# Sharing the last layer-2 bias and ReLU between the Scalar and Vector engines, with a new semaphore into layer 3

A Trainium2 kernel in raw Bass, reviewed for correctness before it was run.

## The reference

~~~python
import numpy as np
import jax
import jax.numpy as jnp
def _softmax(x, axis=-1):
    return jax.nn.softmax(x, axis=axis)
def _gelu(x):
    return jax.nn.gelu(x, approximate=True)
def _silu(x):
    return jax.nn.silu(x)
def _sigmoid(x):
    return jax.nn.sigmoid(x)
def _layernorm(x, axis=-1, eps=1e-05):
    m = jnp.mean(x, axis=axis, keepdims=True)
    v = jnp.var(x, axis=axis, keepdims=True)
    return (x - m) / jnp.sqrt(v + eps)
def _scatter_add(tgt, idx, src, axis=0):
    return tgt.at[idx].add(src)
def _segment_sum(src, seg, n):
    return jax.ops.segment_sum(src, seg, n)
kernel_name = 'mk_dlrm_tower_d1_rec_r8_ed173d'
def setup_inputs(seed: int=0):
    np.random.seed(seed)
    _w = jnp.asarray
    def _rec_inputs():
        import jax
        import jax.numpy as jnp
        _tk = jax.random.key(seed)
        dense_ctx = jax.random.normal(jax.random.fold_in(_tk, 190), (512, 16), jnp.float32)
        ids = jnp.stack([jax.random.randint(jax.random.fold_in(_tk, 200 + f), (512,), 0, v, jnp.int32) for f, v in enumerate([12500, 1000, 12500, 1000, 12500, 1000, 1250, 12500, 1250, 1000, 1250, 125000, 12500, 1250, 125000, 12500, 12500, 1000, 1250, 1000, 12500, 1000, 12500, 1000, 1000, 1250, 12500, 1250, 1250, 1000, 125000, 125000, 12500, 12500, 1250, 125000, 125000, 1250, 1000, 1250])], axis=1)
        tbl_0 = 0.05 * jax.random.normal(jax.random.fold_in(_tk, 500 + 0), (12500, 32), jnp.float32)
        tbl_1 = 0.05 * jax.random.normal(jax.random.fold_in(_tk, 500 + 1), (1000, 32), jnp.float32)
        tbl_2 = 0.05 * jax.random.normal(jax.random.fold_in(_tk, 500 + 2), (12500, 32), jnp.float32)
        tbl_3 = 0.05 * jax.random.normal(jax.random.fold_in(_tk, 500 + 3), (1000, 32), jnp.float32)
        tbl_4 = 0.05 * jax.random.normal(jax.random.fold_in(_tk, 500 + 4), (12500, 32), jnp.float32)
        tbl_5 = 0.05 * jax.random.normal(jax.random.fold_in(_tk, 500 + 5), (1000, 32), jnp.float32)
        tbl_6 = 0.05 * jax.random.normal(jax.random.fold_in(_tk, 500 + 6), (1250, 32), jnp.float32)
        tbl_7 = 0.05 * jax.random.normal(jax.random.fold_in(_tk, 500 + 7), (12500, 32), jnp.float32)
        tbl_8 = 0.05 * jax.random.normal(jax.random.fold_in(_tk, 500 + 8), (1250, 32), jnp.float32)
        tbl_9 = 0.05 * jax.random.normal(jax.random.fold_in(_tk, 500 + 9), (1000, 32), jnp.float32)
        tbl_10 = 0.05 * jax.random.normal(jax.random.fold_in(_tk, 500 + 10), (1250, 32), jnp.float32)
        tbl_11 = 0.05 * jax.random.normal(jax.random.fold_in(_tk, 500 + 11), (125000, 32), jnp.float32)
        tbl_12 = 0.05 * jax.random.normal(jax.random.fold_in(_tk, 500 + 12), (12500, 32), jnp.float32)
        tbl_13 = 0.05 * jax.random.normal(jax.random.fold_in(_tk, 500 + 13), (1250, 32), jnp.float32)
        tbl_14 = 0.05 * jax.random.normal(jax.random.fold_in(_tk, 500 + 14), (125000, 32), jnp.float32)
        tbl_15 = 0.05 * jax.random.normal(jax.random.fold_in(_tk, 500 + 15), (12500, 32), jnp.float32)
        tbl_16 = 0.05 * jax.random.normal(jax.random.fold_in(_tk, 500 + 16), (12500, 32), jnp.float32)
        tbl_17 = 0.05 * jax.random.normal(jax.random.fold_in(_tk, 500 + 17), (1000, 32), jnp.float32)
        tbl_18 = 0.05 * jax.random.normal(jax.random.fold_in(_tk, 500 + 18), (1250, 32), jnp.float32)
        tbl_19 = 0.05 * jax.random.normal(jax.random.fold_in(_tk, 500 + 19), (1000, 32), jnp.float32)
        tbl_20 = 0.05 * jax.random.normal(jax.random.fold_in(_tk, 500 + 20), (12500, 32), jnp.float32)
        tbl_21 = 0.05 * jax.random.normal(jax.random.fold_in(_tk, 500 + 21), (1000, 32), jnp.float32)
        tbl_22 = 0.05 * jax.random.normal(jax.random.fold_in(_tk, 500 + 22), (12500, 32), jnp.float32)
        tbl_23 = 0.05 * jax.random.normal(jax.random.fold_in(_tk, 500 + 23), (1000, 32), jnp.float32)
        tbl_24 = 0.05 * jax.random.normal(jax.random.fold_in(_tk, 500 + 24), (1000, 32), jnp.float32)
        tbl_25 = 0.05 * jax.random.normal(jax.random.fold_in(_tk, 500 + 25), (1250, 32), jnp.float32)
        tbl_26 = 0.05 * jax.random.normal(jax.random.fold_in(_tk, 500 + 26), (12500, 32), jnp.float32)
        tbl_27 = 0.05 * jax.random.normal(jax.random.fold_in(_tk, 500 + 27), (1250, 32), jnp.float32)
        tbl_28 = 0.05 * jax.random.normal(jax.random.fold_in(_tk, 500 + 28), (1250, 32), jnp.float32)
        tbl_29 = 0.05 * jax.random.normal(jax.random.fold_in(_tk, 500 + 29), (1000, 32), jnp.float32)
        tbl_30 = 0.05 * jax.random.normal(jax.random.fold_in(_tk, 500 + 30), (125000, 32), jnp.float32)
        tbl_31 = 0.05 * jax.random.normal(jax.random.fold_in(_tk, 500 + 31), (125000, 32), jnp.float32)
        tbl_32 = 0.05 * jax.random.normal(jax.random.fold_in(_tk, 500 + 32), (12500, 32), jnp.float32)
        tbl_33 = 0.05 * jax.random.normal(jax.random.fold_in(_tk, 500 + 33), (12500, 32), jnp.float32)
        tbl_34 = 0.05 * jax.random.normal(jax.random.fold_in(_tk, 500 + 34), (1250, 32), jnp.float32)
        tbl_35 = 0.05 * jax.random.normal(jax.random.fold_in(_tk, 500 + 35), (125000, 32), jnp.float32)
        tbl_36 = 0.05 * jax.random.normal(jax.random.fold_in(_tk, 500 + 36), (125000, 32), jnp.float32)
        tbl_37 = 0.05 * jax.random.normal(jax.random.fold_in(_tk, 500 + 37), (1250, 32), jnp.float32)
        tbl_38 = 0.05 * jax.random.normal(jax.random.fold_in(_tk, 500 + 38), (1000, 32), jnp.float32)
        tbl_39 = 0.05 * jax.random.normal(jax.random.fold_in(_tk, 500 + 39), (1250, 32), jnp.float32)
        _rk = jax.random.fold_in(_tk, 7)
        W_top1 = 0.0354441 * jax.random.normal(jax.random.fold_in(_tk, 801), (796, 512), jnp.float32)
        W_top2 = 0.0441942 * jax.random.normal(jax.random.fold_in(_tk, 802), (512, 256), jnp.float32)
        W_top3 = 0.0625 * jax.random.normal(jax.random.fold_in(_tk, 803), (256, 1), jnp.float32)
        b_top1 = jnp.zeros((512,), jnp.float32)
        b_top2 = jnp.zeros((256,), jnp.float32)
        return (dense_ctx, ids, tbl_0, tbl_1, tbl_2, tbl_3, tbl_4, tbl_5, tbl_6, tbl_7, tbl_8, tbl_9, tbl_10, tbl_11, tbl_12, tbl_13, tbl_14, tbl_15, tbl_16, tbl_17, tbl_18, tbl_19, tbl_20, tbl_21, tbl_22, tbl_23, tbl_24, tbl_25, tbl_26, tbl_27, tbl_28, tbl_29, tbl_30, tbl_31, tbl_32, tbl_33, tbl_34, tbl_35, tbl_36, tbl_37, tbl_38, tbl_39, W_top1, b_top1, W_top2, b_top2, W_top3)
    dense_ctx, ids, tbl_0, tbl_1, tbl_2, tbl_3, tbl_4, tbl_5, tbl_6, tbl_7, tbl_8, tbl_9, tbl_10, tbl_11, tbl_12, tbl_13, tbl_14, tbl_15, tbl_16, tbl_17, tbl_18, tbl_19, tbl_20, tbl_21, tbl_22, tbl_23, tbl_24, tbl_25, tbl_26, tbl_27, tbl_28, tbl_29, tbl_30, tbl_31, tbl_32, tbl_33, tbl_34, tbl_35, tbl_36, tbl_37, tbl_38, tbl_39, W_top1, b_top1, W_top2, b_top2, W_top3 = _rec_inputs()
    def _L0_rec_setup():
        import jax, jax.numpy as jnp
        import numpy as np
        NUM_FIELDS = 40
        EMBED_DIM = 32
        BATCH = 512
        NUM_PAIRS = NUM_FIELDS * (NUM_FIELDS - 1) // 2
        key = jax.random.key(seed)
        k1, k2 = jax.random.split(key)
        inputs = jax.random.normal(k1, (BATCH, NUM_FIELDS, EMBED_DIM), dtype=jnp.float32)
        std = (2.0 / (EMBED_DIM + EMBED_DIM)) ** 0.5
        bilinear_matrices = jax.random.normal(k2, (NUM_PAIRS, EMBED_DIM, EMBED_DIM), dtype=jnp.float32) * std
        return {'inputs': inputs, 'bilinear_matrices': bilinear_matrices}
    _L0_rec_all = _L0_rec_setup()
    _L0_rec_in = {k: v for k, v in _L0_rec_all.items() if k in ('bilinear_matrices',)}
    del _L0_rec_all
    return {'dense_ctx': dense_ctx, 'ids': ids, 'tbl_0': tbl_0, 'tbl_1': tbl_1, 'tbl_2': tbl_2, 'tbl_3': tbl_3, 'tbl_4': tbl_4, 'tbl_5': tbl_5, 'tbl_6': tbl_6, 'tbl_7': tbl_7, 'tbl_8': tbl_8, 'tbl_9': tbl_9, 'tbl_10': tbl_10, 'tbl_11': tbl_11, 'tbl_12': tbl_12, 'tbl_13': tbl_13, 'tbl_14': tbl_14, 'tbl_15': tbl_15, 'tbl_16': tbl_16, 'tbl_17': tbl_17, 'tbl_18': tbl_18, 'tbl_19': tbl_19, 'tbl_20': tbl_20, 'tbl_21': tbl_21, 'tbl_22': tbl_22, 'tbl_23': tbl_23, 'tbl_24': tbl_24, 'tbl_25': tbl_25, 'tbl_26': tbl_26, 'tbl_27': tbl_27, 'tbl_28': tbl_28, 'tbl_29': tbl_29, 'tbl_30': tbl_30, 'tbl_31': tbl_31, 'tbl_32': tbl_32, 'tbl_33': tbl_33, 'tbl_34': tbl_34, 'tbl_35': tbl_35, 'tbl_36': tbl_36, 'tbl_37': tbl_37, 'tbl_38': tbl_38, 'tbl_39': tbl_39, 'W_top1': W_top1, 'b_top1': b_top1, 'W_top2': W_top2, 'b_top2': b_top2, 'W_top3': W_top3, 'L0_rec_bilinear_matrices': _L0_rec_in['bilinear_matrices']}
def reference(dense_ctx, ids, tbl_0, tbl_1, tbl_2, tbl_3, tbl_4, tbl_5, tbl_6, tbl_7, tbl_8, tbl_9, tbl_10, tbl_11, tbl_12, tbl_13, tbl_14, tbl_15, tbl_16, tbl_17, tbl_18, tbl_19, tbl_20, tbl_21, tbl_22, tbl_23, tbl_24, tbl_25, tbl_26, tbl_27, tbl_28, tbl_29, tbl_30, tbl_31, tbl_32, tbl_33, tbl_34, tbl_35, tbl_36, tbl_37, tbl_38, tbl_39, W_top1, b_top1, W_top2, b_top2, W_top3, L0_rec_bilinear_matrices):
    import jax
    import jax.numpy as jnp
    def _L0_rec_ref(inputs, bilinear_matrices):
        import jax, jax.numpy as jnp
        import numpy as np
        NUM_FIELDS = 40
        EMBED_DIM = 32
        BATCH = 512
        NUM_PAIRS = NUM_FIELDS * (NUM_FIELDS - 1) // 2
        num_fields = inputs.shape[1]
        iidx, jidx = jnp.triu_indices(num_fields, k=1)
        xi = inputs[:, iidx, :]
        xj = inputs[:, jidx, :]
        out = jnp.einsum('bpd,pde,bpe->bp', xi, bilinear_matrices, xj)
        return out
    e = jnp.stack([tbl_0[ids[:, 0]], tbl_1[ids[:, 1]], tbl_2[ids[:, 2]], tbl_3[ids[:, 3]], tbl_4[ids[:, 4]], tbl_5[ids[:, 5]], tbl_6[ids[:, 6]], tbl_7[ids[:, 7]], tbl_8[ids[:, 8]], tbl_9[ids[:, 9]], tbl_10[ids[:, 10]], tbl_11[ids[:, 11]], tbl_12[ids[:, 12]], tbl_13[ids[:, 13]], tbl_14[ids[:, 14]], tbl_15[ids[:, 15]], tbl_16[ids[:, 16]], tbl_17[ids[:, 17]], tbl_18[ids[:, 18]], tbl_19[ids[:, 19]], tbl_20[ids[:, 20]], tbl_21[ids[:, 21]], tbl_22[ids[:, 22]], tbl_23[ids[:, 23]], tbl_24[ids[:, 24]], tbl_25[ids[:, 25]], tbl_26[ids[:, 26]], tbl_27[ids[:, 27]], tbl_28[ids[:, 28]], tbl_29[ids[:, 29]], tbl_30[ids[:, 30]], tbl_31[ids[:, 31]], tbl_32[ids[:, 32]], tbl_33[ids[:, 33]], tbl_34[ids[:, 34]], tbl_35[ids[:, 35]], tbl_36[ids[:, 36]], tbl_37[ids[:, 37]], tbl_38[ids[:, 38]], tbl_39[ids[:, 39]]], axis=1)
    z = _L0_rec_ref(e, L0_rec_bilinear_matrices)
    z = z.reshape(z.shape[0], -1)
    h = jnp.concatenate([z, dense_ctx], axis=1)
    h = jnp.maximum(h @ W_top1 + b_top1, 0.0)
    h = jnp.maximum(h @ W_top2 + b_top2, 0.0)
    y = h @ W_top3
    return y
_drawn_inputs = setup_inputs
def setup_inputs(seed=0):
    import zlib
    import numpy as np
    out = dict(_drawn_inputs(seed))
    spreads = {'b_top1': (0.0, 0.1), 'b_top2': (0.0, 0.1)}
    factors = {'tbl_0': 3.545,
     'tbl_1': 3.496,
     'tbl_2': 3.452,
     'tbl_3': 2.998,
     'tbl_4': 3.186,
     'tbl_5': 3.057,
     'tbl_6': 3.445,
     'tbl_7': 3.457,
     'tbl_8': 2.914,
     'tbl_9': 3.097,
     'tbl_10': 3.108,
     'tbl_11': 3.366,
     'tbl_12': 2.848,
     'tbl_13': 3.184,
     'tbl_14': 3.05,
     'tbl_15': 3.273,
     'tbl_16': 3.224,
     'tbl_17': 3.118,
     'tbl_18': 3.545,
     'tbl_19': 3.353,
     'tbl_20': 2.893,
     'tbl_21': 3.4,
     'tbl_22': 3.086,
     'tbl_23': 3.026,
     'tbl_24': 3.35,
     'tbl_25': 3.405,
     'tbl_26': 3.024,
     'tbl_27': 3.334,
     'tbl_28': 3.02,
     'tbl_29': 3.127,
     'tbl_30': 3.025,
     'tbl_31': 2.921,
     'tbl_32': 3.287,
     'tbl_33': 3.074,
     'tbl_34': 3.175,
     'tbl_35': 3.076,
     'tbl_36': 3.409,
     'tbl_37': 3.197,
     'tbl_38': 3.402,
     'tbl_39': 3.211}
    for name, (base, spread) in spreads.items():
        noise = np.random.default_rng([zlib.crc32(name.encode()), seed]).standard_normal(out[name].shape)
        drawn = base * np.exp(spread * noise) if base else spread * noise
        out[name] = jnp.asarray(drawn.astype(out[name].dtype))
    for name, factor in factors.items():
        out[name] = (out[name] * factor).astype(out[name].dtype)
    return out
~~~

## The kernel before

This version passed the check below.

~~~python
from contextlib import ExitStack
import numpy as np
import concourse.bass as bass
from concourse import mybir
F32 = mybir.dt.float32
I32 = mybir.dt.int32
I16 = mybir.dt.int16
U16 = mybir.dt.uint16
U8 = mybir.dt.uint8
BF16 = mybir.dt.bfloat16
ALU = mybir.AluOpType
ACT = mybir.ActivationFunctionType
P = 128
BATCH, FIELDS, DIM, DENSE = 512, 40, 32, 16
BT = BATCH // P
G = P // DIM
GROUPS = FIELDS // G
COUPLES = GROUPS // 2
SPLIT = (5, 0)
UNITS = GROUPS * GROUPS // 2 - 1
PER_BLOCK = DIM // G
BLOCKS = -(-UNITS // PER_BLOCK)
FIRST_UNITS = UNITS - (BLOCKS - 1) * PER_BLOCK
N1, N2 = 512, 256
M1, M2 = N1 // P, N2 // P
FIELD = [
    [1, 3, 5, 9], [17, 19, 21, 23], [0, 2, 4, 7], [6, 8, 10, 13], [12, 15, 16, 20],
    [18, 25, 27, 28], [22, 26, 32, 33], [11, 14, 30, 31], [35, 36, 24, 29], [38, 34, 37, 39],
]
HOT_POS = [0, 1, 3, 5]
HOT_ROWS = [8, 8, 10, 10]
HOTS = len(HOT_POS)
MAX_ROWS = max(HOT_ROWS)
ROUND = [(o, r) for o in range(HOTS) for r in range(HOT_ROWS[o])]
GATHER_POS = [t for t in range(GROUPS) if t not in HOT_POS]
GATHERS = len(GATHER_POS)
CHUNKS = BATCH // DIM
PICKED_FIRST = {2: (5, 4)}
UNIT = []
for c in range(COUPLES):
    UNIT += [(t, u) for t in PICKED_FIRST.get(c, (2 * c, 2 * c + 1)) for u in range(2 * c) if (t, u) != SPLIT]
    UNIT += [(2 * c, 2 * c), (2 * c + 1, 2 * c + 1)]
FREE_ROW = [1, 0, 1, 2, 3]
STARS = [
    [None, "a0 a2 a3 b0", "a0 a3 b0 b1", "a0 b0 b1 b2", "a0 b1 b2 b3", "a0 a1 b2 b3", "a0 a1 a2 b3", "a0 a1 a2 a3"],
    ["a1 a2 a3 b0", None, "a1 a3 b0 b1", "a1 b0 b1 b2", "a1 b1 b2 b3", "a0 a1 b2 b3", "a0 a1 a2 b3", "a0 a1 a2 a3"],
    ["a1 a2 a3 b0", "a2 a3 b0 b1", None, "a2 b0 b1 b2", "a2 b1 b2 b3", "a0 a2 b2 b3", "a0 a1 a2 b3", "a0 a1 a2 a3"],
    ["a3 b0 b1 b2", "a0 a3 b0 b1", "a0 a1 a3 b0", None, "a3 b1 b2 b3", "a2 a3 b2 b3", "a1 a2 a3 b3", "a0 a1 a2 a3"],
]
MIX_RING = 2
def leaves(g, s):
    star = STARS[FREE_ROW[g // 2]][G * (g % 2) + s]
    return star and [(g - g % 2 + "ab".index(v[0]), int(v[1])) for v in star.split()]
def mix_row(g, s):
    free = FREE_ROW[g // 2]
    return s - (s > free) if g % 2 == 0 else s
def mix_slot(g, s):
    return GROUPS + 3 * (g % (2 * MIX_RING)) + mix_row(g, s)
def partner(t, u, s):
    if t != u:
        return t
    if t % 2 == 0 and s == FREE_ROW[t // 2]:
        return SPLIT[0] if t > 0 else t
    if t % 2 == 1 and s == G - 1:
        return t ^ 1
    return mix_slot(t, s)
def moving(t, u, s):
    return SPLIT[1] if t == u and 0 < t and t % 2 == 0 and s == FREE_ROW[t // 2] else u
def place(t, u, s):
    return s ^ int(partner(t, u, s & ~1) > partner(t, u, s | 1))
def mix_pieces(g):
    pieces = []
    for s in range(G):
        if leaves(g, s) is None or (g % 2 == 1 and s == G - 1):
            continue
        for jj, (source, q) in enumerate(leaves(g, s)):
            if jj > 0 and pieces[-1][2] == source and pieces[-1][3] + pieces[-1][4] == q:
                pieces[-1][4] += 1
            else:
                pieces.append([mix_slot(g, s), jj, source, q, 1])
    return pieces
HEAD_AFTER = 2
REST_AFTER = 4
MATS_EARLY = 4
W1_EARLY = 5
Y_SLOTS = 3
PROD_UNITS = 4
LAG = 2
WARM = 14
HOT_RING = 6
UPPER_LEAD = 2
BY_SCALAR = {14: 0, 33: 1}
ONES_RING = 2
EARLY_UNIT = {31: 0, 34: 1, 36: 2}
LATE_SUMS = {2: [], **{k: [k - 3] for k in range(3, 10)}, 10: [7, 8]}
PIECE_RING = 2
HOT_BANK = [(0, 1), (2, 3), (4, 5), (6, 7)]
MAT_CHUNKS = [2, 2, 4, 4, 6, 6, 8, 8, 9]
MAT0 = [sum(MAT_CHUNKS[:c]) for c in range(len(MAT_CHUNKS) + 1)]
SEL_COLS = DIM - G
L1_HALF = BATCH // 2
L1_STEP = [(b, m) for b in range(1, BLOCKS - 1) for m in range(M1)]
LATE_SLOT = [(2 * UNITS - 3 + n) % Y_SLOTS for n in range(Y_SLOTS)]
LATE_BANK = [2 * LATE_SLOT[1], 2 * LATE_SLOT[1] + 1, 2 * LATE_SLOT[0], 2 * LATE_SLOT[0] + 1]
L2_BANK = [2 * LATE_SLOT[2], 2 * LATE_SLOT[2] + 1]
QUARTERS = 4
TURN_STEPS = [17, 23, 31, 39]
AFTER = {
    "l1": sorted([*(k for k in range(11, UNITS) if k - 1 not in TURN_STEPS), *TURN_STEPS, 45, 48]),
    "turn": [1, 10, 17, 23, 31, 39],
}
def place_of(k):
    if k < FIRST_UNITS:
        return 0, k
    b, r = divmod(k - FIRST_UNITS, PER_BLOCK)
    return b + 1, r
def last_unit(b):
    return FIRST_UNITS + b * PER_BLOCK - 1
def schedule():
    steps = []
    for k in range(UNITS + LAG):
        if k < UNITS:
            steps.append(("unit", k))
        for summed in LATE_SUMS.get(k, [k - LAG] if k >= LAG else []):
            steps.append(("sum", summed))
            b, r = place_of(summed)
            if summed == last_unit(b):
                steps.append(("z", b))
        steps += [("l1", n) for n, after in enumerate(AFTER["l1"]) if after == k]
    return steps
def picked(o):
    return sum(HOT_ROWS[:o + 1])
def first_round(o):
    return sum(HOT_ROWS[:o])
def bass_dlrm_tower(nc, ids, rows, hot_ids, numbers, negatives, hot_tables, dense, mats, w1, b1, w2, b2, w3, select, out):
    steps = schedule()
    def x_there(engine, t):
        if t in HOT_POS:
            engine.wait_ge(x_out, 2 * HOT_POS.index(t) + 2)
        else:
            engine.wait_ge(turned, GATHER_POS.index(t) + 1)
    vector_rounds = [j for j in range(len(ROUND)) if j not in BY_SCALAR]
    scalar_rounds = [j for j in range(len(ROUND)) if j in BY_SCALAR]
    with ExitStack() as ctx:
        def sb(name, shape, dt=F32):
            return ctx.enter_context(nc.sbuf_tensor(name, shape, dt))
        def ps(name, shape, dt=F32):
            return ctx.enter_context(nc.psum_tensor(name, shape, dt))
        def sem(name):
            return ctx.enter_context(nc.semaphore(name))
        ids_sb = sb("ids_sb", [P, 2, GATHERS * CHUNKS], I32)
        row = sb("row", [P, GATHERS * CHUNKS], I32)
        x_rows = sb("x_rows", [P, GATHERS, CHUNKS, DIM])
        xt = sb("xt", [P, GROUPS + 3 * 2 * MIX_RING, BATCH])
        m_sb = sb("m_sb", [P, UNITS, P])
        prod = sb("prod", [P, PROD_UNITS, G, BATCH])
        z_t = sb("z_t", [P, BLOCKS, BATCH])
        y = sb("y", [P, P])
        w2_sb = sb("w2_sb", [P, M1, N2])
        w3_sb = sb("w3_sb", [P, M2, DIM])
        b1_sb = sb("b1_sb", [P, M1])
        b2_sb = sb("b2_sb", [P, M2])
        sel = sb("sel", [P, SEL_COLS + DIM])
        hot_id = sb("hot_id", [P, HOTS, G * BATCH], I16)
        number = sb("number", [P, HOTS, MAX_ROWS])
        negative = sb("negative", [P, len(BY_SCALAR) + 1])
        hot = sb("hot", [P, HOT_RING, G, BATCH], BF16)
        table = sb("table", [P, HOTS, G, MAX_ROWS * DIM])
        plane = sb("plane", [P, PIECE_RING, 2, G, MAX_ROWS * DIM], BF16)
        layer_cols = hot_id[:].rearrange("p o c -> p (o c)").bitcast(F32)
        h1 = layer_cols[:, 0:M1 * BATCH].rearrange("p (m b) -> p m b", m=M1)
        h2 = layer_cols[:, M1 * BATCH:(M1 + M2) * BATCH].rearrange("p (c b) -> p c b", c=M2)
        weight_cols = table[:].rearrange("p o f c -> p (o f c)")
        w1_sb = weight_cols[:, 0:BLOCKS * N1].rearrange("p (b n) -> p b n", b=BLOCKS)
        hot_cols = hot[:].rearrange("p n f c -> p (n f c)").bitcast(F32)
        plane_cols = plane[:].rearrange("p n s f c -> p (n s f c)").bitcast(F32)
        row_cols = x_rows[:].rearrange("p g c d -> p (g c d)")
        part_sb = [None, None, hot_cols[:, 0:M1 * BATCH], hot_cols[:, M1 * BATCH:2 * M1 * BATCH], plane_cols[:, 0:M1 * BATCH],
                   row_cols[:, 0:M1 * BATCH]]
        part_free = [None, None, None, None, None, 4]
        def ones(j):
            if j in BY_SCALAR:
                n = 2 * (scalar_rounds.index(j) % ONES_RING)
                return z_t[:, 1 + n:3 + n, :].rearrange("p b c -> p (b c)").bitcast(BF16).rearrange(
                    "p (f c) -> p f c", f=G)
            return hot[:, vector_rounds.index(j) % HOT_RING, :, :]
        def upper(words):
            return words.bitcast(BF16).rearrange("p f (c two) -> p f c two", two=2)[:, :, :, 1]
        def low_byte(words, n):
            return words.bitcast(U8).rearrange("p f (c four) -> p f c four", four=4)[:, :, :, n]
        def halves(words, dt):
            return words.bitcast(dt).rearrange("p (b two) -> p b two", two=2)
        y_ps = ps("y_ps", [P, 2 * Y_SLOTS, BATCH])
        z_ps = ps("z_ps", [P, BATCH])
        t_ps = ps("t_ps", [P, BATCH])
        def hot_bank(o, which):
            n = HOT_BANK[o][which]
            return y_ps[:, n, :] if n < 2 * Y_SLOTS else (z_ps[:] if n == 2 * Y_SLOTS else t_ps[:])
        ids_in = sem("ids_in")
        cleared = sem("cleared")
        ones_half = sem("ones_half")
        ones_done = sem("ones_done")
        row_done = sem("row_done")
        number_in = sem("number_in")
        negative_in = sem("negative_in")
        hot_id_in = [sem(f"hot_id_in{o}") for o in range(HOTS)]
        table_in = [sem(f"table_in{o}") for o in range(HOTS)]
        sel_in = sem("sel_in")
        w1_in = sem("w1_in")
        w1_rest_in = sem("w1_rest_in")
        head_in = sem("head_in")
        w2_in = sem("w2_in")
        gathered = [sem(f"gathered{g}") for g in range(GATHERS)]
        mats_in = [sem(f"mats_in{c}") for c in range(len(MAT_CHUNKS))]
        plane_done = [sem(f"plane_done{o}") for o in range(HOTS)]
        hot_done = sem("hot_done")
        hot_used = sem("hot_used")
        turned = sem("turned")
        mixed = [sem(f"mixed{g}") for g in range(GROUPS)]
        part_done = sem("part_done")
        joined = sem("joined")
        x_out = sem("x_out")
        t_out = sem("t_out")
        y_done = sem("y_done")
        prod_done = sem("prod_done")
        sum_done = sem("sum_done")
        z_out = sem("z_out")
        spread = sem("spread")
        z_last = sem("z_last")
        l1_done = sem("l1_done")
        l1_added = sem("l1_added")
        l1_out = sem("l1_out")
        l2_done = sem("l2_done")
        l2_out = sem("l2_out")
        l3_done = sem("l3_done")
        y_out = sem("y_out")
        stored = sem("stored")
        block = ctx.enter_context(nc.Block())
        @block.gpsimd
        def _(pool):
            pool.wait_ge(ids_in, 16)
            nc.gpsimd.tensor_tensor(row[:], ids_sb[:, 0, :], ids_sb[:, 1, :], ALU.add).then_inc(row_done, 1)
            pool.wait_ge(row_done, 1)
            for g in range(GATHERS):
                for c in range(CHUNKS):
                    n = g * CHUNKS + c
                    pool.indirect_dma_start(out=x_rows[:, g, c, :], out_offset=None, in_=rows,
                                            in_offset=bass.IndirectOffsetOnAxis(ap=row[:, n:n + 1], axis=0)
                                            ).then_inc(gathered[g], 16)
            for n, (b, m) in enumerate(L1_STEP):
                if b > 1:
                    pool.wait_ge(t_out, n + 1)
                    if b > 2:
                        pool.wait_ge(joined, L1_STEP.index((b - 1, m)) - M1 + 1)
                    nc.gpsimd.tensor_tensor(h1[:, m, :], part_sb[b][:, m * BATCH:(m + 1) * BATCH], h1[:, m, :],
                                            ALU.add).then_inc(joined, 1)
        @block.sync
        def _(sp):
            def load_mats(c):
                sp.dma_start(m_sb[:, MAT0[c]:MAT0[c + 1], :], mats[:, MAT0[c]:MAT0[c + 1], :]).then_inc(mats_in[c], 16)
            def load_hot_ids(o):
                sp.dma_start(hot_id[:, o, :], hot_ids[:, o, :]).then_inc(hot_id_in[o], 16)
            def load_tables(o):
                cols = slice(0, HOT_ROWS[o] * DIM)
                sp.dma_start(table[:, o, :, cols], hot_tables[:, o, :, cols]).then_inc(table_in[o], 16)
            sp.dma_start(ids_sb[:], ids).then_inc(ids_in, 16)
            load_hot_ids(0)
            load_tables(0)
            load_hot_ids(1)
            load_tables(1)
            load_hot_ids(2)
            load_tables(2)
            load_hot_ids(3)
            load_tables(3)
            for c in range(MATS_EARLY):
                load_mats(c)
            sp.dma_start(b1_sb[:], b1).then_inc(head_in, 16)
            sp.dma_start(b2_sb[:], b2).then_inc(head_in, 16)
            sp.dma_start(w3_sb[:], w3).then_inc(head_in, 16)
            for g in range(GROUPS):
                if g == HEAD_AFTER:
                    sp.dma_start(w1_sb[:, 0:W1_EARLY, :], w1[:, 0:W1_EARLY, :]).then_inc(w1_in, 16)
                if g == REST_AFTER:
                    for c in range(MATS_EARLY, len(MAT_CHUNKS)):
                        load_mats(c)
                    sp.wait_ge(hot_used, len(ROUND))
                    sp.dma_start(w1_sb[:, W1_EARLY:, :], w1[:, W1_EARLY:, :]).then_inc(w1_rest_in, 16)
                    sp.dma_start(w2_sb[:], w2).then_inc(w2_in, 16)
                if g >= 2 * MIX_RING:
                    sp.wait_ge(prod_done, 2 * UNIT.index((g - 2 * MIX_RING, g - 2 * MIX_RING)) + 2)
                x_there(sp, g)
                x_there(sp, g ^ 1)
                for slot, jj, source, q, n in mix_pieces(g):
                    sp.dma_start(xt[jj * DIM:(jj + n) * DIM, slot, :],
                                 xt[q * DIM:(q + n) * DIM, source, :]).then_inc(mixed[g], 16)
            sp.wait_ge(y_out, 1)
            sp.dma_start(out.rearrange("(q b) o -> q (b o)", q=QUARTERS), y[0:P:DIM, :]).then_inc(stored, 16)
            sp.wait_ge(stored, 16)
        @block.scalar
        def _(act):
            act.dma_start(number[:], numbers).then_inc(number_in, 16)
            act.dma_start(negative[:], negatives).then_inc(negative_in, 16)
            act.dma_start(sel[:], select).then_inc(sel_in, 16)
            def make_planes(o):
                pieces = 2 if o == 0 else 1
                n = HOT_ROWS[o] * DIM // pieces
                act.wait_ge(table_in[o], 16)
                if o >= PIECE_RING:
                    act.wait_ge(hot_used, picked(o - PIECE_RING))
                for piece in range(pieces):
                    cols = slice(piece * n, (piece + 1) * n)
                    for byte in (1, 0):
                        nc.scalar.activation(plane[:, o % PIECE_RING, byte, :, cols], low_byte(table[:, o, :, :], byte)[:, :, cols],
                                             ACT.Copy, scale=256.0 if byte else 1.0).then_inc(plane_done[o], 1)
            def make_ones(j):
                o, r = ROUND[j]
                n = scalar_rounds.index(j)
                act.wait_ge(hot_id_in[o], 16)
                act.wait_ge(negative_in, 16)
                columns = ones(j).rearrange("p f b -> p (f b)")
                nc.scalar.activation(columns, hot_id[:, o, :], ACT.Abs, bias=negative[:, n:n + 1]).then_inc(ones_half, 1)
                act.wait_ge(ones_half, n + 1)
                nc.scalar.activation(columns, columns, ACT.Relu, bias=negative[:, len(BY_SCALAR):],
                                     scale=-1.0).then_inc(ones_done, 1)
            def rebuild(o):
                words = xt[:, HOT_POS[o], :]
                act.wait_ge(hot_used, picked(o) - UPPER_LEAD)
                nc.scalar.activation(halves(words, BF16)[:, :, 1], hot_bank(o, 0), ACT.Copy).then_inc(x_out, 1)
                act.wait_ge(hot_used, picked(o))
                nc.scalar.activation(halves(words, U16)[:, :, 0], hot_bank(o, 1), ACT.Copy).then_inc(x_out, 1)
            make_planes(0)
            make_planes(1)
            make_ones(scalar_rounds[0])
            rebuild(0)
            make_planes(2)
            rebuild(1)
            make_planes(3)
            make_ones(scalar_rounds[1])
            rebuild(2)
            rebuild(3)
            for what, k in steps:
                if what == "l1" and k % 2 == 1:
                    b, m = L1_STEP[k // 2]
                    act.wait_ge(part_done, k // 2 + 1)
                    if b == 1:
                        if m == 0:
                            act.wait_ge(head_in, 16 * 3)
                        nc.scalar.activation(h1[:, m, :], t_ps[:], ACT.Identity, bias=b1_sb[:, m:m + 1]).then_inc(t_out, 1)
                    else:
                        if m == 0 and part_free[b]:
                            act.wait_ge(turned, part_free[b])
                        nc.scalar.activation(part_sb[b][:, m * BATCH:(m + 1) * BATCH], t_ps[:], ACT.Copy).then_inc(t_out, 1)
                if what == "z" and k < BLOCKS - 1:
                    act.wait_ge(sum_done, last_unit(k) + 1)
                    nc.scalar.activation(z_t[:, k, :], z_ps[:], ACT.Copy).then_inc(z_out, 1)
                    if k == 0:
                        act.wait_ge(z_out, 1)
                        for q in range(G):
                            for s in range(G):
                                if s != q:
                                    act.dma_start(z_t[q * DIM + s * G:q * DIM + (s + 1) * G, 0, :],
                                                  z_t[s * DIM + s * G:s * DIM + (s + 1) * G, 0, :]).then_inc(spread, 16)
                            act.dma_start(z_t[q * DIM + DENSE:(q + 1) * DIM, 0, :], dense).then_inc(spread, 16)
            for m in range(M1):
                act.wait_ge(l1_added, m + 1)
                nc.scalar.activation(h1[:, m, :], h1[:, m, :], ACT.Relu).then_inc(l1_out, 1)
            for c in range(M2):
                act.wait_ge(l2_done, c + 1)
                nc.scalar.activation(h2[:, c, :], y_ps[:, L2_BANK[c], :], ACT.Relu,
                                     bias=b2_sb[:, c:c + 1]).then_inc(l2_out, 1)
            act.wait_ge(l3_done, 1)
            nc.scalar.activation(y[:], t_ps[:, 0:P], ACT.Copy).then_inc(y_out, 1)
        @block.vector
        def _(dve):
            nc.vector.memset(prod[:, 0, 0, :], 0.0).then_inc(cleared, 1)
            dve.wait_ge(number_in, 16)
            for k in range(len(ROUND)):
                o, r = ROUND[k]
                if r == 0:
                    dve.wait_ge(hot_id_in[o], 16)
                if k not in BY_SCALAR:
                    n = vector_rounds.index(k)
                    if n >= HOT_RING:
                        dve.wait_ge(hot_used, vector_rounds[n - HOT_RING] + 1)
                    nc.vector.tensor_scalar(ones(k).rearrange("p f b -> p (f b)"), hot_id[:, o, :],
                                            number[:, o, r:r + 1], None, ALU.is_equal).then_inc(hot_done, 1)
            for k in range(UNITS):
                for g in [g for g, before in enumerate(AFTER["turn"]) if before == k]:
                    t = GATHER_POS[g]
                    dve.wait_ge(gathered[g], 16 * CHUNKS)
                    nc.vector.transpose(xt[:, t, :], x_rows[:, g, :, :].rearrange("p c d -> p (c d)")).then_inc(turned, 1)
                t, u = UNIT[k]
                if u != t and all(v == w or v != t for v, w in UNIT[:k]):
                    x_there(dve, t)
                if u == t:
                    dve.wait_ge(mixed[t], 16 * len(mix_pieces(t)))
                    x_there(dve, t ^ 1)
                    if t % 2 == 0 and t > 0:
                        x_there(dve, SPLIT[0])
                    pairs = [sorted(partner(t, u, s) for s in (2 * half, 2 * half + 1)) for half in range(2)]
                    partners = [xt[:, low:high + 1:high - low, :] for low, high in pairs]
                else:
                    partners = [xt[:, t, :].unsqueeze(1).to_broadcast([P, 2, BATCH])] * 2
                for half in range(2):
                    slot = (2 * k + half) % Y_SLOTS
                    dve.wait_ge(y_done, 2 * k + half + 1)
                    if half == 0 and k >= PROD_UNITS:
                        dve.wait_ge(sum_done, k - PROD_UNITS + 1)
                    nc.vector.tensor_tensor(prod[:, k % PROD_UNITS, 2 * half:2 * half + 2, :],
                                            y_ps[:, 2 * slot:2 * slot + 2, :], partners[half],
                                            ALU.mult).then_inc(prod_done, 1)
            dve.wait_ge(sum_done, UNITS)
            nc.vector.tensor_copy(z_t[:, BLOCKS - 1, :], z_ps[:]).then_inc(z_last, 1)
            for m in range(M1):
                dve.wait_ge(joined, L1_STEP.index((BLOCKS - 2, m)) - M1 + 1)
                dve.wait_ge(l1_done, m + 1)
                nc.vector.tensor_tensor(h1[:, m, :], y_ps[:, LATE_BANK[m], :], h1[:, m, :], ALU.add).then_inc(l1_added, 1)
        @block.tensor
        def _(pe):
            chunks_seen = 0
            def by_columns(bank, weights, columns, start, stop):
                for q in range(G):
                    last = nc.tensor.matmul(bank[q * DIM:(q + 1) * DIM, :], weights[:, q * DIM:(q + 1) * DIM], columns,
                                            start=start, stop=stop, skip_group_check=True)
                return last
            def first_block():
                pe.wait_ge(spread, 16 * G * G)
                for m in range(M1):
                    rows = slice(m * DIM, (m + 1) * DIM)
                    nc.tensor.matmul(y_ps[:, LATE_BANK[m], :], w1_sb[rows, 0, m * P:(m + 1) * P], z_t[rows, 0, :],
                                     start=True, stop=False, skip_group_check=True)
            def first_steps(k):
                nonlocal chunks_seen
                t, u = UNIT[k]
                if MAT0[chunks_seen] <= k:
                    pe.wait_ge(mats_in[chunks_seen], 16)
                    chunks_seen += 1
                if all(w != u for _, w in UNIT[:k]):
                    x_there(pe, u)
                for s in range(G):
                    half = 2 * k + s // 2
                    slot = half % Y_SLOTS
                    if s % 2 == 0 and half >= Y_SLOTS:
                        pe.wait_ge(prod_done, half - Y_SLOTS + 1)
                    elif s % 2 == 0:
                        pe.wait_ge(x_out, 2 * half + 2)
                    rows = slice(s * DIM, (s + 1) * DIM)
                    last = nc.tensor.matmul(y_ps[:, 2 * slot + place(t, u, s) % 2, :], m_sb[rows, k, :], xt[rows, moving(t, u, s), :],
                                            start=True, stop=True)
                    if s % 2 == 1:
                        last.then_inc(y_done, 1)
            pe.wait_ge(cleared, 1)
            zeros = prod[:, 0, 0, :].bitcast(BF16)
            for _ in range(WARM):
                nc.tensor.matmul(y_ps[:, 0, :], zeros[:, BATCH:BATCH + P], zeros[:, 0:BATCH], start=True, stop=True)
            def pick(j, piece, bank, first, last):
                o, r = ROUND[j]
                for f in range(G):
                    done = nc.tensor.matmul(bank[f * DIM:(f + 1) * DIM, :], piece[:, f, r * DIM:(r + 1) * DIM], ones(j)[:, f, :],
                                            start=first, stop=last, skip_group_check=True)
                return done
            for j in range(len(ROUND) + UPPER_LEAD):
                if j in EARLY_UNIT:
                    first_steps(EARLY_UNIT[j])
                if j < len(ROUND):
                    o, r = ROUND[j]
                    if j in BY_SCALAR:
                        pe.wait_ge(ones_done, scalar_rounds.index(j) + 1)
                    else:
                        pe.wait_ge(hot_done, vector_rounds.index(j) + 1)
                    if r == 0:
                        pe.wait_ge(table_in[o], 16)
                    pick(j, upper(table[:, o, :, :]), hot_bank(o, 0), r == 0, r == HOT_ROWS[o] - 1)
                if j >= UPPER_LEAD:
                    o, r = ROUND[j - UPPER_LEAD]
                    if r == 0:
                        pe.wait_ge(plane_done[o], 2)
                    if o == 0 and r == HOT_ROWS[0] // 2:
                        pe.wait_ge(plane_done[o], 4)
                    pick(j - UPPER_LEAD, plane[:, o % PIECE_RING, 1, :, :], hot_bank(o, 1), r == 0, False)
                    pick(j - UPPER_LEAD, plane[:, o % PIECE_RING, 0, :, :], hot_bank(o, 1), False,
                         r == HOT_ROWS[o] - 1).then_inc(hot_used, 1)
            for what, k in steps:
                if what == "l1":
                    n, half = divmod(k, 2)
                    b, m = L1_STEP[n]
                    if half == 0:
                        if n == 0:
                            pe.wait_ge(w1_in, 16)
                            pe.wait_ge(x_out, 2 * HOTS)
                        else:
                            pe.wait_ge(t_out, n)
                        if (b, m) == (W1_EARLY, 0):
                            pe.wait_ge(w1_rest_in, 16)
                        pe.wait_ge(z_out, b + 1)
                    part = slice(half * L1_HALF, (half + 1) * L1_HALF)
                    last = by_columns(t_ps[:, part], w1_sb[:, b, m * P:(m + 1) * P], z_t[:, b, part], True, True)
                    if half == 1:
                        last.then_inc(part_done, 1)
                if what == "unit":
                    if k not in EARLY_UNIT.values():
                        first_steps(k)
                if what == "sum":
                    b, r = place_of(k)
                    first = r == 0
                    if k == 0:
                        pe.wait_ge(sel_in, 16)
                        pe.wait_ge(x_out, 2 * HOTS)
                    if r == 0 and b >= 1:
                        pe.wait_ge(z_out, b)
                    pe.wait_ge(prod_done, 2 * k + 2)
                    for s in range(G):
                        spot = s if b == 0 else r
                        window = sel[:, SEL_COLS - G * spot:SEL_COLS - G * spot + DIM]
                        last = nc.tensor.matmul(z_ps[s * DIM:(s + 1) * DIM, :], window, prod[:, k % PROD_UNITS, place(*UNIT[k], s), :],
                                                start=first, stop=(k == last_unit(b)), skip_group_check=True)
                    last.then_inc(sum_done, 1)
            first_block()
            pe.wait_ge(z_last, 1)
            for m in range(M1):
                by_columns(y_ps[:, LATE_BANK[m], :], w1_sb[:, BLOCKS - 1, m * P:(m + 1) * P],
                           z_t[:, BLOCKS - 1, :], False, True).then_inc(l1_done, 1)
            pe.wait_ge(w2_in, 16)
            for m in range(M1):
                pe.wait_ge(l1_out, m + 1)
                for c in range(M2):
                    last = by_columns(y_ps[:, L2_BANK[c], :], w2_sb[:, m, c * P:(c + 1) * P], h1[:, m, :],
                                      m == 0, m == M1 - 1)
                    if m == M1 - 1:
                        last.then_inc(l2_done, 1)
            pe.wait_ge(t_out, len(L1_STEP))
            for c in range(M2):
                pe.wait_ge(l2_out, c + 1)
                for q in range(QUARTERS):
                    last = nc.tensor.matmul(t_ps[q * DIM:(q + 1) * DIM, 0:P], w3_sb[:, c, :], h2[:, c, q * P:(q + 1) * P],
                                            start=(c == 0), stop=(c == M2 - 1), skip_group_check=True)
            last.then_inc(l3_done, 1)
def pair_index(i, j):
    return i * FIELDS - i * (i + 1) // 2 + j - i - 1
def kernel(**inputs):
    import concourse.bacc as bacc
    from concourse.bass_utils import run_bass_kernel_spmd
    a = {k: np.asarray(v) for k, v in inputs.items()}
    pairs = a["L0_rec_bilinear_matrices"]
    w_top1 = a["W_top1"]
    mats = np.zeros((G, DIM, UNITS, G, DIM), pairs.dtype)
    w1 = np.zeros((BLOCKS, P, N1), w_top1.dtype)
    for k, (t, u) in enumerate(UNIT):
        b, r = place_of(k)
        for s in range(G):
            v, row = moving(t, u, s), partner(t, u, s)
            if t != u or v != u:
                ends = [(row, jj) for jj in range(G)]
            else:
                ends = leaves(t, s) or []
            for jj, (w, q) in enumerate(ends):
                i, j = FIELD[v][s], FIELD[w][q]
                mats[s, :, k, jj, :] = pairs[pair_index(i, j)] if i < j else pairs[pair_index(j, i)].T
                if b == 0:
                    w1[0, G * s + jj::DIM] = w_top1[pair_index(min(i, j), max(i, j))]
                else:
                    w1[b, DIM * s + G * r + jj] = w_top1[pair_index(min(i, j), max(i, j))]
    for q in range(DENSE):
        w1[0, DENSE + q::DIM] = w_top1[FIELDS * (FIELDS - 1) // 2 + q]
    w3 = np.zeros((P, M2, DIM), a["W_top3"].dtype)
    w3[:, :, 0] = a["W_top3"].reshape(M2, P).T
    select = np.zeros((P, SEL_COLS + DIM), np.float32)
    for p in range(P):
        select[p, SEL_COLS + p // DIM] = 1.0
    ids = np.ascontiguousarray(a["ids"])
    lower = ids.view(np.int16).reshape(BATCH, FIELDS, 2)[:, :, 0]
    gather_fields = [f for t in GATHER_POS for f in FIELD[t]]
    by_chunk = ids[:, gather_fields].reshape(CHUNKS, DIM, GATHERS, G)
    sizes = [len(a[f"tbl_{f}"]) for f in gather_fields]
    starts = np.array([sum(sizes[:n]) for n in range(len(sizes))], np.int32).reshape(GATHERS, G)
    first_rows = np.broadcast_to(starts.T[:, None, :, None], (G, DIM, GATHERS, CHUNKS))
    hot_fields = [f for p in HOT_POS for f in FIELD[p]]
    numbers = np.zeros((P, HOTS, MAX_ROWS), np.float32)
    for o in range(HOTS):
        n = HOT_ROWS[o]
        numbers[:, o, :n] = np.arange(P * n).reshape(P, n)
    negatives = np.ones((P, len(BY_SCALAR) + 1), np.float32)
    for n, j in enumerate(sorted(BY_SCALAR)):
        o, r = ROUND[j]
        negatives[:, n] = -(np.arange(P) * HOT_ROWS[o] + r)
    hot_tables = np.zeros((P, HOTS, G, MAX_ROWS, DIM), np.float32)
    for o, t in enumerate(HOT_POS):
        for f in range(G):
            rows = a[f"tbl_{FIELD[t][f]}"]
            padded = np.zeros((P * HOT_ROWS[o], DIM), rows.dtype)
            padded[:len(rows)] = rows
            hot_tables[:, o, f, :HOT_ROWS[o]] = padded.reshape(P, HOT_ROWS[o], DIM)
    arrays = {
        "ids": np.stack([by_chunk.transpose(3, 1, 2, 0), first_rows]).reshape(2, P, GATHERS * CHUNKS).transpose(1, 0, 2),
        "rows": np.concatenate([a[f"tbl_{f}"] for f in gather_fields]),
        "hot_ids": np.broadcast_to(lower[:, hot_fields].T.reshape(1, HOTS, G * BATCH), (P, HOTS, G * BATCH)),
        "numbers": numbers,
        "negatives": negatives,
        "hot_tables": hot_tables.reshape(P, HOTS, G, MAX_ROWS * DIM),
        "dense": a["dense_ctx"].T,
        "mats": mats.reshape(P, UNITS, P),
        "w1": w1.transpose(1, 0, 2),
        "b1": a["b_top1"].reshape(M1, P).T,
        "w2": a["W_top2"].reshape(M1, P, N2).transpose(1, 0, 2),
        "b2": a["b_top2"].reshape(M2, P).T,
        "w3": w3,
        "select": select,
    }
    arrays = {k: np.ascontiguousarray(v) for k, v in arrays.items()}
    nc = bacc.Bacc("TRN2", target_bir_lowering=False, num_devices=1)
    dram = {k: nc.dram_tensor(k, v.shape, mybir.dt.from_np(v.dtype), kind="ExternalInput").ap() for k, v in arrays.items()}
    out = nc.dram_tensor("out", (BATCH, 1), F32, kind="ExternalOutput").ap()
    bass_dlrm_tower(nc, out=out, **dram)
    r = run_bass_kernel_spmd(nc, [arrays], core_ids=[0])
    return r.results[0]["out"]
~~~

## The change

The tail of the kernel is a serial chain: layer-2 matmuls, bias and ReLU out of PSUM, layer-3 matmuls, store. The change shortens it by splitting the bias and ReLU of the last layer-2 chunk by batch columns. ScalarE keeps the first 256 columns, and the otherwise idle VectorE does the other 256 with one add-then-max `tensor_scalar`. The TensorE starts the first two layer-3 quarters on ScalarE's half and waits on the new `l2_rest_out` only before the third quarter.

~~~diff
--- before.py
+++ after.py
@@ -231,8 +231,9 @@
         l1_added = sem("l1_added")
         l1_out = sem("l1_out")
         l2_done = sem("l2_done")
         l2_out = sem("l2_out")
+        l2_rest_out = sem("l2_rest_out")
         l3_done = sem("l3_done")
         y_out = sem("y_out")
         stored = sem("stored")
         block = ctx.enter_context(nc.Block())
@@ -365,9 +366,10 @@
                 act.wait_ge(l1_added, m + 1)
                 nc.scalar.activation(h1[:, m, :], h1[:, m, :], ACT.Relu).then_inc(l1_out, 1)
             for c in range(M2):
                 act.wait_ge(l2_done, c + 1)
-                nc.scalar.activation(h2[:, c, :], y_ps[:, L2_BANK[c], :], ACT.Relu,
+                part = slice(0, BATCH if c < M2 - 1 else BATCH // 2)
+                nc.scalar.activation(h2[:, c, part], y_ps[:, L2_BANK[c], part], ACT.Relu,
                                      bias=b2_sb[:, c:c + 1]).then_inc(l2_out, 1)
             act.wait_ge(l3_done, 1)
             nc.scalar.activation(y[:], t_ps[:, 0:P], ACT.Copy).then_inc(y_out, 1)
         @block.vector
@@ -414,8 +416,12 @@
             for m in range(M1):
                 dve.wait_ge(joined, L1_STEP.index((BLOCKS - 2, m)) - M1 + 1)
                 dve.wait_ge(l1_done, m + 1)
                 nc.vector.tensor_tensor(h1[:, m, :], y_ps[:, LATE_BANK[m], :], h1[:, m, :], ALU.add).then_inc(l1_added, 1)
+            c, part = M2 - 1, slice(BATCH // 2, BATCH)
+            dve.wait_ge(l2_done, M2)
+            nc.vector.tensor_scalar(h2[:, c, part], y_ps[:, L2_BANK[c], part], b2_sb[:, c:c + 1], 0.0,
+                                    ALU.add, ALU.max).then_inc(l2_rest_out, 1)
         @block.tensor
         def _(pe):
             chunks_seen = 0
             def by_columns(bank, weights, columns, start, stop):
@@ -531,8 +537,10 @@
             pe.wait_ge(t_out, len(L1_STEP))
             for c in range(M2):
                 pe.wait_ge(l2_out, c + 1)
                 for q in range(QUARTERS):
+                    if c == M2 - 1 and q == QUARTERS // 2:
+                        pe.wait_ge(l2_rest_out, 1)
                     last = nc.tensor.matmul(t_ps[q * DIM:(q + 1) * DIM, 0:P], w3_sb[:, c, :], h2[:, c, q * P:(q + 1) * P],
                                             start=(c == 0), stop=(c == M2 - 1), skip_group_check=True)
             last.then_inc(l3_done, 1)
 def pair_index(i, j):
~~~

## The check

The check is the build for the chip, then a run in the instruction-level simulator with its race detector on. The run must end, and the outputs must be finite and agree with the reference within bounds. The ways it can end:

A. it passes
B. a data race: two accesses to the same memory (SBUF, PSUM or DRAM) that nothing orders, a PSUM bank conflict among them
C. a semaphore race: a wait that different increments can meet, or an increment or clear that is not ordered with a wait and can change what the wait sees
D. deadlock or hang: instructions wait on each other for ever, whether the build finds the cycle, the simulator stops, or the run times out
E. NaN or inf turns up in an output or on the way
F. wrong values: finite, but they differ from the reference by more than the check allows
G. a read of memory that was never written or still holds another tile's data, or an access out of bounds
H. the build refuses the kernel: no space, an operand or instruction that the hardware rules do not allow, or a check of the builder such as low-precision accumulation
I. the chip stops the program with an error

## The review, before the run

**PSUM bank of the split chunk (most doubtful).** `UNITS` is 49, so `LATE_SLOT` is [95%3, 96%3, 97%3] = [2, 0, 1]. That gives `LATE_BANK` = [0, 1, 4, 5] and `L2_BANK` = [2, 3].
- `y_ps[:, 3, :]` is [128, 512] fp32, exactly one 2 KiB bank over all four quadrants.
- ScalarE reads columns 0:256 of bank 3 after `act.wait_ge(l2_done, c + 1)` with c = 1. VectorE reads columns 256:512 of bank 3 after `dve.wait_ge(l2_done, M2)`. Both waits are for the value 2.
- Nothing orders the two reads. ScalarE signals `l2_out` and VectorE signals `l2_rest_out`, and only the TensorE waits on those. Neither engine waits for the other.
- The overlap is also likely in time. ScalarE handles chunk 0 from bank 2 while the TensorE finishes chunk 1, so both engines can be waiting when `l2_done` reaches 2.
- The column ranges are disjoint, so there is no byte race. The Trainium skill's PSUM page, however, keys collisions on bank × 32-partition quadrant. It reports ScalarE-read against VectorE-read as raising the error even for disjoint columns of one bank.
- The earlier version never does this. Its engines meet in a bank only through a semaphore, such as `y_done`/`prod_done`, `sum_done`/`z_out`, `part_done`/`t_out`, `l1_done`. Its pass therefore says nothing about two concurrent readers.
- A split by partitions on quadrant boundaries, separate banks, or one engine waiting for the other would have avoided this.

**TensorE writes to bank 3.** The last write is m = 3, c = 1, and it carries the second `l2_done` increment. Both readers wait for 2. ScalarE's chunk 0 is in bank 2 while the TensorE writes bank 3. Safe.

**`h2` handover.** ScalarE writes chunk 0 whole and chunk 1 columns 0:256. VectorE writes chunk 1 columns 256:512. Layer-3 quarters q = 0, 1 of c = 1 read columns 0:256 after `l2_out` ≥ 2. q = 2 is preceded by `pe.wait_ge(l2_rest_out, 1)`, and q = 3 follows it in order. Every column is written and waited for.

**`h2` reuse of `hot_id`.** `h2` is fp32 columns 2048:3072 of the overlay, which is the storage of `hot_id[:, 2, :]`. Its readers are VectorE rounds 16–25, which finished long before through `hot_done` and the TensorE. ScalarE's rounds 14 and 33 read positions 1 and 3. Safe.

**`b2_sb` on VectorE.** VectorE has no direct `head_in` wait. ScalarE waits `head_in` ≥ 48 before its first layer-1 evacuation and later signals `l1_out`. The TensorE waits `l1_out` ≥ 4 before the final `l2_done`. The load is ordered transitively, as the TensorE's existing read of `w3_sb` already is.

**Semaphores and progress.** `l2_done` still gets 2 increments, `l2_out` 2, and `l2_rest_out` 1 against a wait for 1. VectorE's new wait follows its four `l1_added` increments, which the layer-2 matmuls need, so there is no cycle. About 71 semaphores are allocated, under the 256 on the core, of which some are reserved.

**Operands and numerics.** `tensor_scalar` takes one PSUM tensor, a [128, 1] fp32 pointer scalar and an immediate 0.0, with `ALU.add, ALU.max`. The argument order matches the existing call. Shapes are [128, 256] on both sides and the output is fp32 in SBUF. max(x + b, 0) equals the ReLU with bias. No uninitialised read appears.

**Layer 3.** `t_ps` is protected by `t_out`, and accumulation per quadrant is unchanged.

**Least trust:** the paired reads of `y_ps[:, L2_BANK[c], part]` on two engines. What remains uncertain is whether the detector counts two readers of one bank as a conflict, or only pairs with a write.

A 0.31, B 0.62, C 0.01, D 0.01, E 0.005, F 0.01, G 0.005, H 0.02, I 0.01

Forecast: B.

## The result

The version failed with a data race.

~~~text
PsumBankConflict: PSUM bank conflict (core 0): Activation READ(y_ps) and the earlier DVE READ(y_ps) both use PSUM bank 3, partitions 0-31, and nothing orders them: the earlier instruction is DVE instruction #145 and engine Activation is only synchronized with DVE instructions through #144. Two engines may not access one 2048-byte PSUM bank within the same 32-partition quadrant at the same time, reads included and whether or not their bytes overlap (here partitions 0-127 on DVE and 0-127 on Activation): the bank is one single-ported RAM per partition and the hardware does not arbitrate. On trn2 the NEFF runs to completion and NRT reports TRAINIUM_NC_ERROR_TYPE_PSUM_COLLISION (NRT_EXEC_COMPLETED_WITH_ERR, code 1004), a colliding read can return corrupted data and a colliding Activation or DVE write is mostly dropped; measured for every pairing of a PE write, an Activation read or write and a DVE read or write in one block, clean across quadrants and across banks. Order the two with a semaphore wait, or put them on different banks. (neuron-cc's scheduler fences such pairs, in a pass concourse does not run; Tile serializes the accesses to each PSUM bank.)
Prior Instruction I-1012 : DVE TensorScalarPtr wait:S[l2_done]>=2 out=[dt.float32@hot_id_set+2816:[[4096, 128], [1, 256]]] in=[dt.float32@y_ps_set+1792:[[3072, 128], [1, 256]], dt.float32@b2_sb_set+1:[[2, 128], [1, 1]], 0] op0=AluOpType.add reverse0=False op1=AluOpType.max reverse1=False apply_transpose=False is_tensor_scalar_addr=False is_scalar_tensor_tensor=False is_tensor_tensor_scan=False negate_second_output=False  update:S[l2_rest_out]++1
Current Instruction I-639 : ACT Activation wait:S[l2_done]>=2 out=[dt.float32@hot_id_set+2560:[[4096, 128], [1, 256]]] in=[dt.float32@y_ps_set+1536:[[3072, 128], [1, 256]], dt.float32@b2_sb_set+1:[[2, 128], [1, 1]], 1, 0] func=ActivationFunctionType.Relu  update:S[l2_out]++1
~~~

## The repair

A later version passed the same check. Against the failing version:

~~~diff
--- before.py
+++ after.py
@@ -104,6 +104,7 @@
 LATE_BANK = [2 * LATE_SLOT[1], 2 * LATE_SLOT[1] + 1, 2 * LATE_SLOT[0], 2 * LATE_SLOT[0] + 1]
 L2_BANK = [2 * LATE_SLOT[2], 2 * LATE_SLOT[2] + 1]
 QUARTERS = 4
+L2_PIECE = [(0, slice(0, BATCH)), (1, slice(0, BATCH // 2)), (1, slice(BATCH // 2, BATCH))]
 TURN_STEPS = [17, 23, 31, 39]
 AFTER = {
     "l1": sorted([*(k for k in range(11, UNITS) if k - 1 not in TURN_STEPS), *TURN_STEPS, 45, 48]),
@@ -193,6 +194,8 @@
         y_ps = ps("y_ps", [P, 2 * Y_SLOTS, BATCH])
         z_ps = ps("z_ps", [P, BATCH])
         t_ps = ps("t_ps", [P, BATCH])
+        def l2_bank(n):
+            return z_ps[:] if n == len(L2_PIECE) - 1 else y_ps[:, L2_BANK[n], :]
         def hot_bank(o, which):
             n = HOT_BANK[o][which]
             return y_ps[:, n, :] if n < 2 * Y_SLOTS else (z_ps[:] if n == 2 * Y_SLOTS else t_ps[:])
@@ -201,6 +204,7 @@
         ones_half = sem("ones_half")
         ones_done = sem("ones_done")
         row_done = sem("row_done")
+        rows_done = sem("rows_done")
         number_in = sem("number_in")
         negative_in = sem("negative_in")
         hot_id_in = [sem(f"hot_id_in{o}") for o in range(HOTS)]
@@ -240,9 +244,11 @@
         @block.gpsimd
         def _(pool):
             pool.wait_ge(ids_in, 16)
-            nc.gpsimd.tensor_tensor(row[:], ids_sb[:, 0, :], ids_sb[:, 1, :], ALU.add).then_inc(row_done, 1)
+            nc.gpsimd.tensor_tensor(row[:, 0:CHUNKS], ids_sb[:, 0, 0:CHUNKS], ids_sb[:, 1, 0:CHUNKS], ALU.add).then_inc(row_done, 1)
             pool.wait_ge(row_done, 1)
             for g in range(GATHERS):
+                if g == 1:
+                    pool.wait_ge(rows_done, 1)
                 for c in range(CHUNKS):
                     n = g * CHUNKS + c
                     pool.indirect_dma_start(out=x_rows[:, g, c, :], out_offset=None, in_=rows,
@@ -294,9 +300,6 @@
                 for slot, jj, source, q, n in mix_pieces(g):
                     sp.dma_start(xt[jj * DIM:(jj + n) * DIM, slot, :],
                                  xt[q * DIM:(q + n) * DIM, source, :]).then_inc(mixed[g], 16)
-            sp.wait_ge(y_out, 1)
-            sp.dma_start(out.rearrange("(q b) o -> q (b o)", q=QUARTERS), y[0:P:DIM, :]).then_inc(stored, 16)
-            sp.wait_ge(stored, 16)
         @block.scalar
         def _(act):
             act.dma_start(number[:], numbers).then_inc(number_in, 16)
@@ -365,16 +368,19 @@
             for m in range(M1):
                 act.wait_ge(l1_added, m + 1)
                 nc.scalar.activation(h1[:, m, :], h1[:, m, :], ACT.Relu).then_inc(l1_out, 1)
-            for c in range(M2):
-                act.wait_ge(l2_done, c + 1)
-                part = slice(0, BATCH if c < M2 - 1 else BATCH // 2)
-                nc.scalar.activation(h2[:, c, part], y_ps[:, L2_BANK[c], part], ACT.Relu,
-                                     bias=b2_sb[:, c:c + 1]).then_inc(l2_out, 1)
+            for n, (c, part) in enumerate(L2_PIECE[:-1]):
+                act.wait_ge(l2_done, n + 1)
+                nc.scalar.activation(h2[:, c, part], l2_bank(n)[:, part], ACT.Relu, bias=b2_sb[:, c:c + 1]).then_inc(l2_out, 1)
             act.wait_ge(l3_done, 1)
             nc.scalar.activation(y[:], t_ps[:, 0:P], ACT.Copy).then_inc(y_out, 1)
+            act.wait_ge(y_out, 1)
+            act.dma_start(out.rearrange("(q b) o -> q (b o)", q=QUARTERS), y[0:P:DIM, :]).then_inc(stored, 16)
+            act.wait_ge(stored, 16)
         @block.vector
         def _(dve):
             nc.vector.memset(prod[:, 0, 0, :], 0.0).then_inc(cleared, 1)
+            dve.wait_ge(ids_in, 16)
+            nc.vector.tensor_tensor(row[:, CHUNKS:], ids_sb[:, 0, CHUNKS:], ids_sb[:, 1, CHUNKS:], ALU.add).then_inc(rows_done, 1)
             dve.wait_ge(number_in, 16)
             for k in range(len(ROUND)):
                 o, r = ROUND[k]
@@ -417,9 +423,11 @@
                 dve.wait_ge(joined, L1_STEP.index((BLOCKS - 2, m)) - M1 + 1)
                 dve.wait_ge(l1_done, m + 1)
                 nc.vector.tensor_tensor(h1[:, m, :], y_ps[:, LATE_BANK[m], :], h1[:, m, :], ALU.add).then_inc(l1_added, 1)
-            c, part = M2 - 1, slice(BATCH // 2, BATCH)
-            dve.wait_ge(l2_done, M2)
-            nc.vector.tensor_scalar(h2[:, c, part], y_ps[:, L2_BANK[c], part], b2_sb[:, c:c + 1], 0.0,
+            n = len(L2_PIECE) - 1
+            c, part = L2_PIECE[n]
+            dve.wait_ge(head_in, 16 * 3)
+            dve.wait_ge(l2_done, n + 1)
+            nc.vector.tensor_scalar(h2[:, c, part], l2_bank(n)[:, part], b2_sb[:, c:c + 1], 0.0,
                                     ALU.add, ALU.max).then_inc(l2_rest_out, 1)
         @block.tensor
         def _(pe):
@@ -529,8 +537,8 @@
             pe.wait_ge(w2_in, 16)
             for m in range(M1):
                 pe.wait_ge(l1_out, m + 1)
-                for c in range(M2):
-                    last = by_columns(y_ps[:, L2_BANK[c], :], w2_sb[:, m, c * P:(c + 1) * P], h1[:, m, :],
+                for n, (c, part) in enumerate(L2_PIECE):
+                    last = by_columns(l2_bank(n)[:, part], w2_sb[:, m, c * P:(c + 1) * P], h1[:, m, part],
                                       m == 0, m == M1 - 1)
                     if m == M1 - 1:
                         last.then_inc(l2_done, 1)
~~~

## Which parts matter

Each of these was run through the same check:

- only the part of the repair at lines 107 to 107 (from `TURN_STEPS = [17, 23, 31, 39]`) of the failing version: failed with a data race, as before
- the repair without its part at lines 243 to 246 (from `nc.gpsimd.tensor_tensor(row[:], ids_sb[:, 0, :], ids_sb[:, 1, :], ALU.`) of the failing version: failed with a data race ("RaceCondition: Single-core race (core 0) / WRITE(row) without proper synchronization with prior op WRITE(row) which is DVE instruction #2, but this WRITE is only synchronized with DVE instructions through #0. / Prior Instruction I-646 : DVE ADD32_U16LIMBS wait:S[ids_in]>=16 out=[dt.uint16@row_set+32:[[192, 128], [1, 160]]] in=[dt.uint16@ids_sb_set+32:[[384, 128], [1, 160]], dt.uint16@ids_sb_set+224:[[384, 128], [1, 160]], 0, 0] isa_opcode=174 verify=True op_name=ADD32_U16LIMBS rd1_en=True subdim=8 shape=CustomDveShape.TTSS imm2=16 row=1 perf_max=1 statef")
- the repair without its part at lines 297 to 375 (from `sp.wait_ge(y_out, 1)`) of the failing version: passed the check
- the repair without its part at lines 378 to 378 (from `dve.wait_ge(number_in, 16)`) of the failing version: deadlocked ("DeadlockException: Deadlock detected! / simulate(): machine quiescent with 14 timeline(s) still parked — deadlock: /   core 0 I-105: parked on SemWait { wait: SyncWait { sync_type: semaphore, id: 105, ant_name: Some("rows_done"), wait_mode: sem_ge_imm, wait_value: Some(1), wait_reg: None }, receive_overhead_ns: 8 }")
- the repair without its part at lines 420 to 533 (from `c, part = M2 - 1, slice(BATCH // 2, BATCH)`) of the failing version: failed with a data race, as before

## Why

**The fault.** The change lets two engines read one PSUM bank with nothing between them.

The ScalarE line is `nc.scalar.activation(h2[:, c, part], y_ps[:, L2_BANK[c], part], ACT.Relu,`. At c = 1 it takes columns 0:256. The VectorE line is `nc.vector.tensor_scalar(h2[:, c, part], y_ps[:, L2_BANK[c], part], b2_sb[:, c:c + 1], 0.0,`, and it takes columns 256:512.

`UNITS` is 49, so `LATE_SLOT` is [2, 0, 1] and `L2_BANK` is [2, 3]. Each bank is 512 fp32 columns. The message's offsets `y_ps_set+1536` and `y_ps_set+1792` are 3·512 and 3·512 + 256, which are the two halves of bank 3.

Both instructions carry `S[l2_done]>=2`. That wait orders each reader after the matmuls and leaves the readers unordered against each other. Their own signals, `l2_out` and `l2_rest_out`, are awaited only by the TensorE.

The instruction number agrees. VectorE issues 1 memset, 34 one-hot comparisons, 6 transposes, 98 products, 1 copy of `z_ps` and 4 adds, which makes 144. The new `tensor_scalar` is #145. ScalarE last learns of VectorE's progress through `act.wait_ge(l1_added, m + 1)` at m = 3, whose increment comes from #144. Hence "only synchronized with DVE instructions through #144".

The bytes do not overlap. The checker's rule is bank × 32-partition quadrant, reads included, and both operands span partitions 0-127.

**What removes it.** The repair gives the second half its own bank:
- `L2_PIECE` cuts layer 2 into three pieces.
- `l2_bank(n)` sends the last piece to `z_ps[:]`.
- The TensorE loop writes `l2_bank(n)[:, part]` and increments `l2_done` three times.
- VectorE waits for 3 and reads `z_ps`.

ScalarE still reads bank 3 and VectorE no longer reads it in the tail. `z_ps` is free by then, because the TensorE passes `pe.wait_ge(z_last, 1)`, signalled by VectorE's last copy out of it, before any layer-2 matmul. This cures the conflict by separating the banks.

The runs support this. `L2_PIECE` alone fails as before, and the repair without the VectorE tail and TensorE loop fails as before. The helper `l2_bank` was not run apart, but those lines call it.

**What is unrelated.** The repair without lines 297 to 375 passes. So moving the output store to ScalarE is not needed, and neither is rewriting its ReLU loop. The old loop reads the same two slices on the same waits, 1 and 2.

The split of the `row` addition between GpSimd and VectorE is separate work. Dropping only one side of it creates a new fault: a write race on `row`, or a deadlock. In the deadlock, GpSimd's `pool.wait_ge(rows_done, 1)` stands before gather group 1, and the only line that increments `rows_done` has been left out.

**Not settled.** The added `dve.wait_ge(head_in, 16 * 3)` came together with the bank change and was never run apart. ScalarE's earlier `head_in` wait appears to order the `b2_sb` load through `l1_out` and `l2_done`. Making one reader wait for the other's semaphore would follow the message's advice: not run.

## On a chip

Yes, it can, when the two reads overlap in time. The tool message and the Trainium skill's PSUM page both say that a ScalarE read with a VectorE read in one bank and quadrant raises the collision error even on disjoint columns, that the run finishes with status 1004, and that colliding reads can return wrong data. How often these two reads would overlap on a chip is not shown.

## The review in hindsight

The review was right in letter and cause. The deciding step was computing `L2_BANK` = [2, 3] and then asking what orders the two readers of bank 3. It found that both wait only for `l2_done` ≥ 2 and that "Neither engine waits for the other." It then judged the pair by bank and quadrant, so disjoint columns did not close the suspicion.

It also declined to take comfort from the earlier version's pass, since that version never had two engines reading one bank unordered. Of the fixes it listed, separate banks is the one the repair uses.

Its stated doubt, whether the checker counts two readers, was fair. The run settles it: reads are included. Its finding that `b2_sb` was ordered transitively is not refuted by the runs.

## What to carry to other kernels

When work on one PSUM tile is split between ScalarE and VectorE, compute the bank number of each half and look for a semaphore between the two engines. Unordered accesses by the two engines to disjoint columns of one bank conflict where they share a 32-partition quadrant, even when both sides only read. A shared wait on the producer orders each reader after the producer and leaves the readers unordered against each other. The passing repair gives each half its own bank; when doing so, check that the earlier users of the new bank are ordered before it.
